# A change to a kernel

A Trainium2 kernel in raw Bass. Each change is traced through the code before it is run; then its result is given, and at the end why.

## The inputs

From the reference program:

~~~python
kernel_name = 'mk_cond_seq_d2_seqx_r2_309a82'
~~~

The reference program's inputs, by name, type and shape:

~~~text
x: float32 [128, 128, 512]
itok_B_0_7: int32 [128]
condB_theta: float32 [128]
condB_phi: float32 [128]
L0_cond_Wi: float32 [8, 512, 2048]
L0_cond_bi: float32 [8, 2048]
L0_cond_Wo: float32 [8, 2048, 512]
L0_cond_bo: float32 [8, 512]
L0_cond_gamma: float32 [8, 512]
L0_cond_beta: float32 [8, 512]
~~~

## The kernel

This version passes the check below. Parts that the changes do not touch are left out, as marked.

~~~python
import concourse.bass as bass
from concourse import mybir
from contextlib import ExitStack
F32 = mybir.dt.float32
F16 = mybir.dt.float16
I32 = mybir.dt.int32
ALU = mybir.AluOpType
ACT = mybir.ActivationFunctionType
AX = mybir.AxisListType
ADD_LANES = bass.bass_isa.ReduceOp.add
P = 128
BANK = 512
LN_EPS = 1e-12
EXP1 = 1 << 23
EXP2 = 1 << 24
SCALE, INVERSE, BOUND = 204, 50, 65
SCALE_F, INVERSE_F = 268, -14
TWO_PI_PARTS = (6.28125, 0.0019350051879882812, 3.0199159819567e-07)
TO_INTEGER = 1.5 * 2.0 ** 23
BELOW_PI = 3.1415925
class Steps:
    def __init__(self, engine, sem):
        self.engine, self.sem, self.n = engine, sem, 0
    def step(self, ins):
        ins.then_inc(self.sem, 1)
        self.n += 1
        self.engine.wait_ge(self.sem, self.n)
    def clear(self):
        self.engine.sem_clear(self.sem)
        self.n = 0
def expert_mlp_rotate_kernel(nc, x, itok, theta, phi, Wi, bi, Wo, bo, gamma, beta, out):
    S, T, H = x.shape
    E, _, I = Wi.shape
    KH, KI = H // P, I // P
    NB = I // BANK
    GC = KI // NB
    Q = 4
    QN = H * I // P // Q
    XB = 5
    WO_SPLIT = 2
    assert T == P and S == P and H == BANK and E % 2 == 0 and NB == Q == KH
    ctx = ExitStack()
    with ctx:
        def sb(name, shape, dt=F32):
            return ctx.enter_context(nc.sbuf_tensor(name, shape, dt))
        def pb(name, shape, dt=F32):
            return ctx.enter_context(nc.psum_tensor(name, shape, dt))
        def sem(name):
            return ctx.enter_context(nc.semaphore(name))
        wi16 = sb("wi16", [P, 2, 2, KH, I], F16)
        wo16 = sb("wo16", [P, 2, 2, KI, H], F16)
        staged = sb("staged", [P, 2, QN])
        bi_all = sb("bi_all", [P, 2, I])
# ... lines 54 to 62 left out
        BATCH, RANK, BUF, EXPERT, BEFORE = 0, S, 2 * S, 3 * S, 3 * S + E
        tok = sb("tok", [P, 7])
        SS, SX, ZS, TM, TB = (tok[:, j:j + 1] for j in range(5))
        HSCALE = [tok[:, j:j + 1] for j in (5, 6)]
        inv = sb("inv", [P, XB, 2])
        ISX, ISH = range(2)
        ex = sb("ex", [P, 2, 4])
        IWI, AWI, NBI, IWO = range(4)
        wscale = sb("wscale", [P, 2])
        ln = sb("ln", [P, 16])
        consts = sb("consts", [P, 6], I32)
        pool_s = sb("pool_s", [P, 4])
        boot_ss = sb("boot_ss", [P, 2 * Q + 2])
        z_ps = pb("z_ps", [P, NB, BANK])
        o_ps = pb("o_ps", [P, 2, BANK])
        r_ps = pb("r_ps", [P, H])
        boot_ps = pb("boot_ps", [P, BANK])
        hid = hT16[:].rearrange("p n a c t -> p (n a c t)").bitcast(F32)
# ... lines 81 to 90 left out
        cols = hid[:, 964:980]
        angle = hid[:, 980:1010]
        spread = hid[:, 1024:1024 + 4 * P]
        turned = hid[:, 1536:1536 + BANK]
        s_idx = sem("s_idx")
        s_angin = sem("s_angin")
        s_iota = sem("s_iota")
# ... lines 98 to 100 left out
        s_ang = sem("s_ang")
        s_sin = sem("s_sin")
        s_less = sem("s_less")
        s_rankp = sem("s_rankp")
        s_onehot = sem("s_onehot")
        s_tabp = sem("s_tabp")
        s_tables = sem("s_tables")
        s_braw = [sem(f"s_braw{i}") for i in range(2 * Q)]
        s_bsq = sem("s_bsq")
        s_bsqp = sem("s_bsqp")
        s_bsum = sem("s_bsum")
        s_bscale = sem("s_bscale")
        s_bhi = sem("s_bhi")
        s_blo = sem("s_blo")
        s_bpool = sem("s_bpool")
        s_bias = [sem(f"s_bias{i}") for i in range(2)]
        s_bgb = [sem(f"s_bgb{i}") for i in range(2)]
        s_bbias = sem("s_bbias")
        s_stage = [sem(f"s_stage{i}") for i in range(2)]
        s_wi = sem("s_wi")
        s_wo = sem("s_wo")
        s_x = [sem(f"s_x{i}") for i in range(2)]
        s_y = sem("s_y")
        s_sq = sem("s_sq")
        s_sx = sem("s_sx")
        s_xT = sem("s_xT")
# ... lines 127 to 140 left out
        block = ctx.enter_context(nc.Block())
        def slot_value(engine, table, s, top, least=0):
            return engine.value_load(tab[0:1, bass.ds(s + table, 1)], min_val=least, max_val=top)
        def pipeline(engine, iteration):
            iteration(1, 1)
            iteration(2, 0)
            with engine.Fori(1, (S - 4) // 2) as i:
                iteration(i * 2 + 1, 1, True)
                iteration(i * 2 + 2, 0, True)
            for s in range(S - 3, S + 2):
                iteration(s, s % 2)
        def there(s, d, inner):
            return inner or 0 <= s + d < S
        def wi_quarter(e, q):
            return Wi[bass.ds(e, 1), q * P:(q + 1) * P, :].rearrange("e p n -> p (e n)")
        def wo_quarter(e, q):
            rows = slice(q * GC * P, (q + 1) * GC * P)
            return Wo[bass.ds(e, 1), rows, :].rearrange("e (c p) n -> p (e c) n", p=P)
        def by_rows(region):
            return region.rearrange("p (c n) -> p c n", n=H)
        def load_bi(queue, e, b, landed):
            queue.dma_start(bi_all[:, b, :], bi[bass.ds(e, 1), :].broadcast_to([P, I])).then_inc(landed, 16)
        def load_bgb(queue, e, b, landed):
            for j, v in enumerate((bo, gamma, beta)):
                queue.dma_start(bgb_all[:, b, j, :], v[bass.ds(e, 1), :].broadcast_to([P, H])).then_inc(landed, 16)
        @block.sync
        def _(sp):
            sp.dma_start(keys_i[:, 0:S], itok.partition_broadcast(P)).then_inc(s_idx, 16)
            sp.dma_start(keys_i[:, S:S + 1], itok.rearrange("(p o) -> p o", o=1)).then_inc(s_idx, 16)
            sp.dma_start(angle[:, 0:1], theta.rearrange("(p o) -> p o", o=1)).then_inc(s_angin, 16)
            sp.dma_start(angle[:, 1:2], phi.rearrange("(p o) -> p o", o=1)).then_inc(s_angin, 16)
            sp.wait_ge(s_tables, 1)
            e0 = slot_value(sp, EXPERT, 0, E - 1)
            raw = wi16[:, 1].rearrange("p a k n -> p (a k n)").bitcast(F32)
            for q in range(Q):
                sp.dma_start(raw[:, q * QN:(q + 1) * QN], wi_quarter(e0, q)).then_inc(s_braw[q], 16)
            load_bi(sp, e0, 0, s_bbias)
            load_bgb(sp, e0, 0, s_bbias)
            def transpose_x(k):
                sp.wait_ge(s_xlo, 1)
                sp.sem_clear(s_xlo)
                sp.dma_start_transpose(xT16[:, k].rearrange("p a k t -> p (a k) t"),
                                       x16[:].rearrange("p a n -> p (a n)")).then_inc(s_xT, 16)
            def transpose_h(n):
                sp.wait_ge(s_hlo[n], 1)
                sp.sem_clear(s_hlo[n])
                sp.dma_start_transpose(hT16[:, n].rearrange("p a c t -> p (a c) t"),
                                       h16[:, n].rearrange("p a t -> p (a t)")).then_inc(s_hT[n], 16)
            def iteration(s, k, inner=False):
                if there(s, -1, inner):
                    transpose_h(NB - 1)
                if there(s, 1, inner):
                    transpose_x(1 - k)
                if there(s, 0, inner):
                    for n in range(NB - 1):
                        transpose_h(n)
            iteration(-1, 1)
            iteration(0, 0)
            pipeline(sp, iteration)
        @block.gpsimd
        def _(pool):
# ... lines 202 to 204 left out
            g.iota(iota_i[:, S:S + 1], [[1, 1]], base=0, channel_multiplier=1)
            for j, c in enumerate((EXP2, EXP1, SCALE * EXP1, INVERSE * EXP1, (INVERSE + 30) * EXP1,
                                   BOUND * EXP1)):
                last = g.memset(consts[:, j:j + 1], c)
            last.then_inc(s_iota, 1)
            def scale_of(ss, scale_out, outs, chain):
                c = consts
                chain.step(g.tensor_tensor(pool_s[:, 1:2].bitcast(I32), ss.bitcast(I32), c[:, 0:1], ALU.divide))
                chain.step(g.tensor_tensor(pool_s[:, 2:3].bitcast(I32), pool_s[:, 1:2].bitcast(I32), c[:, 1:2], ALU.mult))
                t = pool_s[:, 2:3].bitcast(I32)
                if scale_out is not None:
                    chain.step(g.tensor_tensor(scale_out.bitcast(I32), c[:, 2:3], t, ALU.subtract))
                for o, j in outs:
                    chain.step(g.tensor_tensor(o.bitcast(I32), t, c[:, j:j + 1], ALU.add))
            def scales(what, ss, b, chain):
                col = lambda k: ex[:, b, k:k + 1]
                if what == "wi":
                    scale_of(ss, wscale[:, 0:1], [(col(IWI), 3), (col(AWI), 4)], chain)
                elif what == "wo":
                    scale_of(ss, wscale[:, 1:2], [(col(IWO), 3)], chain)
                else:
                    scale_of(ss, None, [(col(NBI), 5)], chain)
            def boot_matrix(m):
                pool.wait_ge(s_bsum, m + 1)
                chain.step(g.partition_all_reduce(pool_s[:, 0:1], boot_ss[:, 2 * Q + m:2 * Q + m + 1], P, ADD_LANES))
                scales(("wi", "wo")[m], pool_s[:, 0:1], 0, chain)
                g.engine_nop().then_inc(s_bscale, 1)
            def boot_bias():
                pool.wait_ge(s_bbias, 64)
                for n in range(NB):
                    piece = bi_all[:, 0, n * BANK:(n + 1) * BANK]
                    chain.step(g.tensor_tensor(y[:] if n else turned, piece, piece, ALU.mult))
                    if n:
                        chain.step(g.tensor_tensor(turned, turned, y[:], ALU.add))
                w = BANK // 2
                while w:
                    chain.step(g.tensor_tensor(turned[:, 0:w], turned[:, 0:w], turned[:, w:2 * w], ALU.add))
                    w //= 2
                scales("bi", turned[:, 0:1], 0, chain)
                g.engine_nop().then_inc(s_bscale, 1)
            PIECE = 512
            def fold(acc):
                w = QN // 2
                while w:
                    chain.step(g.tensor_tensor(acc[:, 0:w], acc[:, 0:w], acc[:, w:2 * w], ALU.add))
                    w //= 2
                return acc[:, 0:1]
            def split(hi, lo, raw, scale):
                chain.step(g.tensor_scalar(hi, raw, scale, 1.0, ALU.mult, ALU.mult))
                chain.step(g.tensor_scalar(raw, raw, scale, 1.0, ALU.mult, ALU.mult))
                chain.step(g.tensor_tensor(lo, raw, hi, ALU.subtract))
            flat = lambda w, b: w[:, b].rearrange("p a k n -> p (a k n)")
            acc0 = flat(wo16, 0).bitcast(F32)[:, Q * QN // 2:Q * QN // 2 + QN]
            first_raw = flat(wi16, 1).bitcast(F32)[:, 0:QN]
            pool.wait_ge(s_braw[0], 16)
            chain.step(g.tensor_tensor(acc0, first_raw, first_raw, ALU.mult))
            chain.step(g.tensor_copy(boot_ss[:, 0:1], fold(acc0)))
            g.engine_nop().then_inc(s_bsqp, 1)
            boot_matrix(0)
            boot_bias()
            boot_matrix(1)
            for q in range(WO_SPLIT, Q):
                pool.wait_ge(s_braw[Q + q], 16)
                for at in range(q * QN, (q + 1) * QN, PIECE):
                    p = slice(at, at + PIECE)
                    split(flat(wo16, 0)[:, p], flat(wo16, 0)[:, Q * QN + at:Q * QN + at + PIECE],
                          flat(wo16, 1).bitcast(F32)[:, p], wscale[:, 1:2])
                g.engine_nop().then_inc(s_bpool, 1)
            pool.wait_ge(s_blo, Q + WO_SPLIT)
            g.engine_nop().then_inc(s_wo, 1)
            def rank(r, b):
                chain.clear()
# ... lines 277 to 279 left out
                def stage(j):
                    m, q = j // (2 * Q), j % Q
                    to = staged[:, j % 2, :]
                    if m == 0:
                        pool.dma_start(to, wi_quarter(e, q)).then_inc(s_stage[j % 2], 16)
                    else:
                        pool.dma_start(by_rows(to), wo_quarter(e, q)).then_inc(s_stage[j % 2], 16)
                def quarter(j):
                    pool.wait_ge(s_stage[j % 2], ((r - 1) * 2 * Q + j // 2 + 1) * 16)
                    return staged[:, j % 2, :]
                def used(j):
                    if j + 2 < 4 * Q:
                        stage(j + 2)
# ... lines 293 to 295 left out
                for m, w in enumerate((wi16, wo16)):
# ... lines 297 to 300 left out
                    for q in range(Q):
                        raw = quarter(j)
                        if j == 0 and not boot:
                            pool.wait_ge(s_res, before)
                        if j == 2 * Q and not boot:
                            pool.wait_ge(s_ln, before)
                        for at in range(0, QN, PIECE):
                            p = slice(at, at + PIECE)
# ... lines 309 to 321 left out
                    if m == 0:
                        pool.wait_ge(s_bias[b], (r + 1) // 2 * 16)
                        chain.step(g.tensor_tensor(acc, bi_all[:, b, :], bi_all[:, b, :], ALU.mult))
                        fold(acc)
# ... lines 326 to 339 left out
        def _(act):
            a = nc.scalar
            chain = Steps(act, s_act)
            def load_x(s, k, b):
                act.dma_start(xbuf[:, bass.ds(s % XB, 1), :].rearrange("p a n -> p (a n)"),
                              x[bass.ds(b, 1), :, :].rearrange("a t n -> t (a n)")).then_inc(s_x[k], 16)
            def x_of(s):
                return xbuf[:, bass.ds(s % XB, 1), :].rearrange("p a n -> p (a n)")
            def fetch_x(s, k):
                b = slot_value(act, BATCH, s, S - 1)
                if not isinstance(s, int) or s >= XB:
                    act.wait_ge(s_res, s - XB + 1)
                load_x(s, k, b)
            def sum_x(s, k):
                act.wait_ge(s_x[k], 16)
                act.sem_clear(s_x[k])
                a.activation(boot_ps[:], x_of(s), ACT.Square, accum_out=SS).then_inc(s_sq, 1)
            def hi_x(s):
                act.wait_ge(s_sx, 1)
                act.sem_clear(s_sx)
                a.activation(x16[:, 0, :], x_of(s), ACT.Copy, scale=SX).then_inc(s_xhi, 1)
            def gelu_bank(s, k, n):
                bank = z_ps[:, n, :]
                act.wait_ge(s_z, s * NB + n + 1)
                a.activation(bank, bank, ACT.Gelu).then_inc(s_gelu, 1)
                act.wait_ge(s_gelu, s * NB + n + 1)
                if not isinstance(s, int) or s >= 1:
                    act.wait_ge(s_hT[n], s * 16)
                a.activation(h16[:, n, 0, :], bank, ACT.Copy, scale=HSCALE[k]).then_inc(s_hhi, 1)
            half = lambda ap, j: ap.rearrange("p (d f) -> p d f", f=4)[:, :, 2 * j:2 * j + 2]
            def turn_own(s):
                for j in range(2):
                    last = a.activation(half(y[:], j), half(r_ps[:], j), ACT.Copy,
                                        scale=rot[:, bass.ds(s, 1), j:j + 1].rearrange("p a n -> p (a n)"))
                last.then_inc(s_turn, 1)
            def store(s):
                b = slot_value(act, BATCH, s, S - 1)
                act.wait_ge(s_done, s + 1)
                act.dma_start(out[bass.ds(b, 1), :, :].rearrange("a t n -> t (a n)"), y[:]).then_inc(s_y, 16)
            def iteration(s, k, inner=False):
                ahead, here, last = there(s, 1, inner), there(s, 0, inner), there(s, -2, inner)
                if ahead:
                    act.wait_ge(s_xT, (s + 1) * 16)
                if here:
                    gelu_bank(s, k, 0)
                if ahead:
                    hi_x(s + 1)
                if there(s, -3, inner):
                    store(s - 3)
                if here:
                    gelu_bank(s, k, 1)
                if there(s, 2, inner):
                    fetch_x(s + 2, k)
                if there(s, -3, inner):
                    act.wait_ge(s_y, (s - 2) * 16)
                if here:
                    gelu_bank(s, k, 2)
                elif last:
                    act.wait_ge(s_ln, s - 1)
                if last:
                    turn_own(s - 2)
                if here:
                    gelu_bank(s, k, 3)
                if there(s, 2, inner):
                    sum_x(s + 2, k)
            raws = [w[:, 1].rearrange("p a k n -> p (a k n)").bitcast(F32) for w in (wi16, wo16)]
            his = [w[:, 0, 0].rearrange("p k n -> p (k n)") for w in (wi16, wo16)]
            drop = his[1].bitcast(F32)[:, 0:QN]
            def squares(m, q):
                act.wait_ge(s_braw[m * Q + q], 16)
                n = m * Q + q
                chain.step(a.activation(drop, raws[m][:, q * QN:(q + 1) * QN], ACT.Square,
                                        accum_out=boot_ss[:, n:n + 1]))
                a.nop().then_inc(s_bsq, 1)
            def hi_parts(m):
                act.wait_ge(s_bscale, (1, 3)[m])
                for q in range((Q, WO_SPLIT)[m]):
                    c = slice(q * QN, (q + 1) * QN)
                    a.activation(his[m][:, c], raws[m][:, c], ACT.Copy,
                                 scale=wscale[:, m:m + 1]).then_inc(s_bhi, 1)
            act.wait_ge(s_tables, 1)
            load_x(0, 0, slot_value(act, BATCH, 0, S - 1))
            act.wait_ge(s_tables, 2)
            e0 = slot_value(act, EXPERT, 0, E - 1)
            fetch_x(1, 1)
            sum_x(0, 0)
            squares(0, 1)
            hi_x(0)
            squares(0, 2)
            squares(0, 3)
            sum_x(1, 1)
            for q in range(Q):
                act.dma_start(by_rows(raws[1][:, q * QN:(q + 1) * QN]),
                              wo_quarter(e0, q)).then_inc(s_braw[Q + q], 16)
            act.wait_ge(s_ang, 1)
            a.activation(angle[:, 20:24], angle[:, 16:20], ACT.Sin).then_inc(s_sin, 1)
            hi_parts(0)
            for q in range(Q):
                squares(1, q)
            iteration(0, 0)
            hi_parts(1)
            pipeline(act, iteration)
            store(S - 1)
            act.wait_ge(s_y, 16 * S)
        @block.vector
        def _(dve):
# ... lines 446 to 448 left out
            step(v.memset(ones, 1.0))
            dve.wait_ge(s_idx, 32)
            dve.wait_ge(s_iota, 1)
            step(v.tensor_copy(keys_e, keys_i))
            step(v.tensor_copy(iota_f, iota_i))
# ... lines 454 to 459 left out
            step(v.tensor_copy(least[:, 1:2], cols[0:1, 5:6]))
            step(v.tensor_scalar(tab[0:1, EXPERT:EXPERT + 1], least[:, 1:2], S.bit_length() - 1, None, ALU.logical_shift_right))
            v.tensor_scalar(tab[0:1, BATCH:BATCH + 1], least[:, 1:2], S - 1, None, ALU.bitwise_and).then_inc(s_tables, 1)
            pos, start, first, rank, fe = (cols[:, j:j + 1] for j in range(5))
            e_col, k_col, i_col = keys_e[:, S:S + 1], keys_k[:, S:S + 1], iota_f[:, S:S + 1]
            step(v.tensor_scalar(less, keys_k[:, 0:S], k_col, None, ALU.is_lt))
            step(v.reduce_sum(pos, less, AX.X))
# ... lines 467 to 470 left out
            step(v.tensor_scalar(onehot, iota_f[:, 0:S], pos, None, ALU.is_equal))
            v.tensor_scalar(less, keys_e[:, 0:S], e_col, None, ALU.is_gt).then_inc(s_less, 1)
            dve.wait_ge(s_rankp, 1)
            step(v.tensor_copy(rank, boot_ps[:, 0:1]))
            step(v.tensor_scalar(onehot_r, iota_f[:, 0:E], rank, None, ALU.is_equal))
            step(v.tensor_scalar(after_r, iota_f[:, 0:E + 1], rank, None, ALU.is_gt))
            v.engine_nop().then_inc(s_onehot, 1)
            dve.wait_ge(s_tabp, 1)
            v.tensor_copy(tab[0:1, BATCH + 1:BATCH + S], boot_ps[0:1, 1:S])
            v.tensor_copy(tab[0:1, EXPERT + 1:EXPERT + E], boot_ps[0:1, 2 * S + 1:2 * S + E])
            v.tensor_copy(tab[0:1, BEFORE:BEFORE + E + 1], boot_ps[0:1, 3 * S:3 * S + E + 1])
            step(v.tensor_copy(tab[0:1, RANK:RANK + S], boot_ps[0:1, S:2 * S]))
            step(v.tensor_scalar(tab[0:1, BUF:BUF + S], tab[0:1, RANK:RANK + S], 1, None, ALU.bitwise_and))
            v.engine_nop().then_inc(s_tables, 1)
            def row(tile, b, cols=slice(None)):
                cols = cols if isinstance(cols, tuple) else (cols,)
                return tile[(slice(None), bass.ds(b, 1), *cols)].rearrange("p a n -> p (a n)")
            def as_int(ap):
                return ap.bitcast(I32)
            def scale_x(s):
                dve.wait_ge(s_sq, s + 1)
                if not isinstance(s, int) or s >= 1:
                    dve.wait_ge(s_xhi, s)
                step(v.tensor_scalar(as_int(TM), as_int(SS), 24, None, ALU.logical_shift_right))
                step(v.tensor_scalar(as_int(row(inv, s % XB, slice(ISX, ISX + 1))), as_int(TM),
                                     float(EXP1), float(INVERSE * EXP1), ALU.mult, ALU.add))
                step(v.tensor_scalar(as_int(SX), as_int(TM), float(-EXP1), float(SCALE * EXP1),
                                     ALU.mult, ALU.add))
                v.engine_nop().then_inc(s_sx, 1)
            def scale_h(s, k, b):
                isx = row(inv, s % XB, slice(ISX, ISX + 1))
                ish = row(inv, s % XB, slice(ISH, ISH + 1))
                of = lambda k: row(ex, b, slice(k, k + 1))
                step(v.tensor_scalar(TB, isx, of(AWI), of(NBI), ALU.mult, ALU.add))
                step(v.tensor_scalar(as_int(TM), as_int(TB), 23, None, ALU.logical_shift_right))
                step(v.tensor_scalar(as_int(HSCALE[k]), as_int(TM), float(-EXP1), float(SCALE_F * EXP1), ALU.mult, ALU.add))
                step(v.tensor_scalar(as_int(ish), as_int(TM), float(EXP1), float(INVERSE_F * EXP1), ALU.mult, ALU.add))
                step(v.tensor_scalar(ZS, isx, of(IWI), None, ALU.mult))
            def z_bank(s, n, b):
                dve.wait_ge(s_g1, s * NB + n + 1)
                hb = slice(n * BANK, (n + 1) * BANK)
                v.scalar_tensor_tensor(out=z_ps[:, n, :], in0=z_ps[:, n, :], scalar=ZS,
                                       in1=row(bi_all, b, hb), op0=ALU.mult, op1=ALU.add).then_inc(s_z, 1)
            def lo_x(s):
                dve.wait_ge(s_xhi, s + 1)
                v.scalar_tensor_tensor(out=x16[:, 1, :], in0=row(xbuf, s % XB), scalar=SX, in1=x16[:, 0, :],
                                       op0=ALU.mult, op1=ALU.subtract).then_inc(s_xlo, 1)
            def lo_group(s, k, n):
                dve.wait_ge(s_hhi, s * NB + n + 1)
                v.scalar_tensor_tensor(out=h16[:, n, 1, :], in0=z_ps[:, n, :], scalar=HSCALE[k], in1=h16[:, n, 0, :],
                                       op0=ALU.mult, op1=ALU.subtract).then_inc(s_hlo[n], 1)
                v.engine_nop().then_inc(s_free, 1)
            os, mean, var, t, rstd = ln[:, 0:1], ln[:, 1:2], ln[:, 2:3], ln[:, 3:4], ln[:, 4:5]
            def residual(s, k, b):
                dve.wait_ge(s_g2, s + 1)
                step(v.tensor_scalar(os, row(inv, s % XB, slice(ISH, ISH + 1)), row(ex, b, slice(IWO, IWO + 1)), None, ALU.mult))
                v.scalar_tensor_tensor(out=r_ps[:], in0=o_ps[:, k, :], scalar=os, in1=row(xbuf, s % XB),
                                       op0=ALU.mult, op1=ALU.add).then_inc(s_res, 1)
            def moments(s, b):
                dve.wait_ge(s_res, s + 1)
                step(v.tensor_tensor(r_ps[:], r_ps[:], row(bgb_all, b, (0, slice(None))), ALU.add))
                step(v.bn_stats(ln[:, 8:14], r_ps[:]))
                step(v.bn_aggr(ln[:, 1:3], ln[:, 8:14]))
                step(v.tensor_scalar(var, var, LN_EPS, None, ALU.add))
            def root():
                step(v.tensor_scalar(as_int(t), as_int(var), 1, None, ALU.logical_shift_right))
                step(v.tensor_scalar(as_int(rstd), as_int(t), -1.0, float(0x5F1FFFF9), ALU.mult, ALU.add))
                step(v.tensor_scalar(t, rstd, rstd, var, ALU.mult, ALU.mult))
                step(v.tensor_scalar(t, t, -0.703952253, 0.703952253 * 2.38924456, ALU.mult, ALU.add))
                step(v.tensor_scalar(rstd, rstd, t, None, ALU.mult))
                step(v.tensor_scalar(t, rstd, rstd, var, ALU.mult, ALU.mult))
                step(v.tensor_scalar(os, t, 0.375, -1.25, ALU.mult, ALU.add))
                step(v.tensor_scalar(t, t, os, 1.875, ALU.mult, ALU.add))
                step(v.tensor_scalar(rstd, rstd, t, None, ALU.mult))
            def normalise(s, b):
                step(v.scalar_tensor_tensor(out=r_ps[:], in0=r_ps[:], scalar=mean, in1=row(bgb_all, b, (1, slice(None))),
                                            op0=ALU.subtract, op1=ALU.mult))
                v.scalar_tensor_tensor(out=r_ps[:], in0=r_ps[:], scalar=rstd, in1=row(bgb_all, b, (2, slice(None))),
                                       op0=ALU.mult, op1=ALU.add).then_inc(s_ln, 1)
            def rotate(s):
                every = lambda ap, j: ap.rearrange("p (d f) -> p f d", f=4)[:, j, :]
                dve.wait_ge(s_turn, s + 1)
                for to, of, sine in ((0, 1, 2), (1, 0, 3), (2, 3, 4), (3, 2, 5)):
                    last = v.scalar_tensor_tensor(out=every(y[:], to), in0=every(r_ps[:], of),
                                                  scalar=row(rot, s, slice(sine, sine + 1)),
                                                  in1=every(y[:], to), op0=ALU.mult, op1=ALU.add)
                last.then_inc(s_done, 1)
            def iteration(s, k, inner=False):
                chain.clear()
                ahead, here = there(s, 1, inner), there(s, 0, inner)
                back, last = there(s, -1, inner), there(s, -2, inner)
                b = r = b2 = None
                if here and not inner and s == 0:
                    b, r = 0, 0
                elif here:
                    b, r = slot_value(dve, BUF, s, 1), slot_value(dve, RANK, s, E - 1)
                if ahead:
                    scale_x(s + 1)
                if last:
                    b2 = slot_value(dve, BUF, s - 2, 1)
                    residual(s - 2, k, b2)
                if here:
                    dve.wait_ge(s_wi, r + 1)
                    scale_h(s, k, b)
                    z_bank(s, 0, b)
                if back:
                    lo_group(s - 1, 1 - k, NB - 1)
                if ahead:
                    lo_x(s + 1)
                if last:
                    moments(s - 2, b2)
                if here:
                    z_bank(s, 1, b)
                    lo_group(s, k, 0)
                if last:
                    root()
                    normalise(s - 2, b2)
                if here:
                    z_bank(s, 2, b)
                    lo_group(s, k, 1)
                    z_bank(s, 3, b)
                    lo_group(s, k, 2)
                if last:
                    rotate(s - 2)
            raws = [w[:, 1].rearrange("p a k n -> p (a k n)").bitcast(F32) for w in (wi16, wo16)]
            his = [w[:, 0, 0].rearrange("p k n -> p (k n)") for w in (wi16, wo16)]
            los = [w[:, 0, 1].rearrange("p k n -> p (k n)") for w in (wi16, wo16)]
            def total(m):
                dve.wait_ge(s_bsq, (Q - 1, 2 * Q - 1)[m])
                if m == 0:
                    dve.wait_ge(s_bsqp, 1)
                step(v.reduce_sum(boot_ss[:, 2 * Q + m:2 * Q + m + 1], boot_ss[:, m * Q:(m + 1) * Q], AX.X))
                v.engine_nop().then_inc(s_bsum, 1)
            def lo_parts(m):
                for q in range((Q, WO_SPLIT)[m]):
                    c = slice(q * QN, (q + 1) * QN)
                    dve.wait_ge(s_bhi, m * Q + q + 1)
                    v.scalar_tensor_tensor(out=los[m][:, c], in0=raws[m][:, c], scalar=wscale[:, m:m + 1],
                                           in1=his[m][:, c], op0=ALU.mult, op1=ALU.subtract).then_inc(s_blo, 1)
                dve.wait_ge(s_blo, (Q, Q + WO_SPLIT)[m])
            scale_x(0)
            lo_x(0)
            dve.wait_ge(s_angin, 32)
            turns, r = angle[:, 4:6], angle[:, 8:10]
            step(v.tensor_scalar(turns, angle[:, 0:2], 1.0 / 6.283185307179586, TO_INTEGER, ALU.mult, ALU.add))
            step(v.tensor_scalar(turns, turns, -TO_INTEGER, None, ALU.add))
            step(v.tensor_copy(r, angle[:, 0:2]))
            for part in TWO_PI_PARTS:
                step(v.scalar_tensor_tensor(out=r, in0=turns, scalar=-part, in1=r, op0=ALU.mult, op1=ALU.add))
            step(v.tensor_scalar(angle[:, 18:20], r, BELOW_PI, -BELOW_PI, ALU.min, ALU.max))
            step(v.scalar_tensor_tensor(out=r, in0=angle[:, 18:20], scalar=-1.0, in1=angle[:, 18:20],
                                        op0=ALU.mult, op1=ALU.max))
            v.tensor_scalar(angle[:, 16:18], r, -1.0, 1.5707963267948966, ALU.mult, ALU.add).then_inc(s_ang, 1)
            total(0)
            dve.wait_ge(s_sin, 1)
            for j in range(4):
                step(v.tensor_copy(spread[:, j * P:(j + 1) * P], angle[:, 20 + j:21 + j].to_broadcast([P, P])))
            v.engine_nop().then_inc(s_onehot, 1)
            lo_parts(0)
            v.engine_nop().then_inc(s_wi, 1)
            dve.wait_ge(s_tabp, 2)
            for col, src, sign in ((0, 0, 1), (1, 1, 1), (2, 2, 1), (3, 2, -1), (4, 3, 1), (5, 3, -1)):
                step(v.tensor_scalar(rot[:, :, col], o_ps[:, 0, src * S:(src + 1) * S], float(sign), None, ALU.mult))
            total(1)
            dve.wait_ge(s_bscale, 2)
            iteration(0, 0)
            lo_parts(1)
            pipeline(dve, iteration)
        @block.tensor
        def _(pe):
            t = nc.tensor
            fe, first, rank = cols[:, 4:5], cols[:, 2:3], cols[:, 3:4]
            pe.wait_ge(s_less, 1)
            t.matmul(boot_ps[:, 0:1], less, first, start=True, stop=True).then_inc(s_rankp, 1)
            pe.wait_ge(s_onehot, 1)
            t.matmul(boot_ps[0:1, 0:S], iota_f[:, S:S + 1], onehot, start=True, stop=True)
            t.matmul(boot_ps[0:1, S:2 * S], rank, onehot, start=True, stop=True)
            t.matmul(boot_ps[0:1, 2 * S:2 * S + E], fe, onehot_r, start=True, stop=True)
            t.matmul(boot_ps[0:1, 3 * S:3 * S + E + 1], ones, after_r, start=True, stop=True).then_inc(s_tabp, 1)
            pe.wait_ge(s_tables, 2)
            PASSES = ((1, 0), (0, 1), (0, 0))
            def first_product_by_quarters():
                for k in range(KH):
                    pe.wait_ge(s_blo, k + 1)
                    for n in range(NB):
                        cs = slice(n * BANK, (n + 1) * BANK)
                        for a, w in PASSES:
                            last = t.matmul(z_ps[:, n, :], xT16[:, 0, a, k, :], wi16[:, 0, w, k, cs],
                                            start=(k == 0 and (a, w) == PASSES[0]),
                                            stop=(k == KH - 1 and (a, w) == PASSES[-1]))
                        if k == KH - 1:
                            last.then_inc(s_g1, 1)
            def first_product(s, j, n, b):
                pe.wait_ge(s_free, (s - 1) * NB + n + 1)
                cs = slice(n * BANK, (n + 1) * BANK)
                for k in range(KH):
                    for a, w in PASSES:
                        last = t.matmul(z_ps[:, n, :], xT16[:, j, a, k, :], wi16[:, bass.ds(b, 1), w, k, cs],
                                        start=(k == 0 and (a, w) == PASSES[0]),
                                        stop=(k == KH - 1 and (a, w) == PASSES[-1]))
                last.then_inc(s_g1, 1)
            def wait_boot_wo(q):
                if q < WO_SPLIT:
                    pe.wait_ge(s_blo, Q + q + 1)
                else:
                    pe.wait_ge(s_bpool, q - WO_SPLIT + 1)
            def second_product(s, j, n, b):
                pe.wait_ge(s_hT[n], (s + 1) * 16)
                for c in range(GC):
                    for a, w in PASSES:
                        last = t.matmul(o_ps[:, j, :], hT16[:, n, a, c, :], wo16[:, bass.ds(b, 1), w, n * GC + c, :],
                                        start=(n == 0 and c == 0 and (a, w) == PASSES[0]),
                                        stop=(n == NB - 1 and c == GC - 1 and (a, w) == PASSES[-1]))
                if n == NB - 1:
                    last.then_inc(s_g2, 1)
            def iteration(s, k, inner=False):
                back, here = there(s, -1, inner), there(s, 0, inner)
                boot = not inner and s == 1
                b = b1 = r1 = None
                if back:
                    b1 = slot_value(pe, BUF, s - 1, 1)
                    if not boot:
                        r1 = slot_value(pe, RANK, s - 1, E - 1)
                if here:
                    b, r = slot_value(pe, BUF, s, 1), slot_value(pe, RANK, s, E - 1)
                    pe.wait_ge(s_xT, (s + 1) * 16)
                    pe.wait_ge(s_wi, r + 1)
                for n in range(NB):
                    if here:
                        first_product(s, k, n, b)
                    if boot:
                        wait_boot_wo(n)
                    elif back and n == 0:
                        pe.wait_ge(s_wo, r1 + 1)
                        if inner or s >= 3:
                            pe.wait_ge(s_res, s - 2)
                    if back:
                        second_product(s - 1, 1 - k, n, b1)
            pe.wait_ge(s_onehot, 2)
            for j in range(4):
                last = t.matmul(o_ps[:, 0, j * S:(j + 1) * S], spread[:, j * P:(j + 1) * P], onehot, start=True, stop=True)
            last.then_inc(s_tabp, 1)
            pe.wait_ge(s_xT, 16)
            first_product_by_quarters()
            pipeline(pe, iteration)
_INS = ["x", "itok_B_0_7", "condB_theta", "condB_phi", "L0_cond_Wi", "L0_cond_bi", "L0_cond_Wo",
        "L0_cond_bo", "L0_cond_gamma", "L0_cond_beta"]
def kernel(**inputs):
    import numpy as np
    import concourse.bacc as bacc
    from concourse import mybir as mb
    from concourse.bass_utils import run_bass_kernel_spmd
    nc = bacc.Bacc("TRN2", target_bir_lowering=False, num_devices=1,
                   dynamic_dma_scratch_size=1024)
    arrays, args = {}, []
    for name in _INS:
        a = np.ascontiguousarray(inputs[name])
        arrays[f"in_{name}"] = a
        args.append(nc.dram_tensor(f"in_{name}", a.shape, mb.dt.from_np(a.dtype), kind="ExternalInput").ap())
    shape = arrays["in_x"].shape
    args.append(nc.dram_tensor("out", shape, mb.dt.float32, kind="ExternalOutput").ap())
    expert_mlp_rotate_kernel(nc, *args)
    result = run_bass_kernel_spmd(nc, [arrays], core_ids=[0])
    return result.results[0]["out"]
~~~

## The check

Each version is built for the chip and then run in the instruction-level simulator with its race detector on. The run must end, and the outputs must be finite and agree with the reference within bounds. A version can fail by a data race, a semaphore race, a deadlock, NaN or inf, wrong values, a read of memory that it has not written, or a refusal by the build. The simulator fills memory that was never written with NaN and refuses most reads of bytes that still belong to an earlier tile.

## Change 1, to the kernel above

~~~diff
--- before.py
+++ after.py
@@ -37,7 +37,6 @@
     Q = 4
     QN = H * I // P // Q
     XB = 5
-    WO_SPLIT = 2
     assert T == P and S == P and H == BANK and E % 2 == 0 and NB == Q == KH
     ctx = ExitStack()
     with ctx:
@@ -72,7 +71,9 @@
         ln = sb("ln", [P, 16])
         consts = sb("consts", [P, 6], I32)
         pool_s = sb("pool_s", [P, 4])
-        boot_ss = sb("boot_ss", [P, 2 * Q + 2])
+        boot_ss = sb("boot_ss", [P, 2 * Q + 3])
+        ones_m = sb("ones_m", [P, P])
+        spare = sb("spare", [P, 1])
         z_ps = pb("z_ps", [P, NB, BANK])
         o_ps = pb("o_ps", [P, 2, BANK])
         r_ps = pb("r_ps", [P, H])
@@ -91,7 +92,6 @@
         cols = hid[:, 964:980]
         angle = hid[:, 980:1010]
         spread = hid[:, 1024:1024 + 4 * P]
-        turned = hid[:, 1536:1536 + BANK]
         s_idx = sem("s_idx")
         s_angin = sem("s_angin")
         s_iota = sem("s_iota")
@@ -107,15 +107,16 @@
         s_tables = sem("s_tables")
         s_braw = [sem(f"s_braw{i}") for i in range(2 * Q)]
         s_bsq = sem("s_bsq")
-        s_bsqp = sem("s_bsqp")
+        s_bsqb = sem("s_bsqb")
         s_bsum = sem("s_bsum")
         s_bscale = sem("s_bscale")
         s_bhi = sem("s_bhi")
         s_blo = sem("s_blo")
-        s_bpool = sem("s_bpool")
+        s_bg2 = sem("s_bg2")
         s_bias = [sem(f"s_bias{i}") for i in range(2)]
         s_bgb = [sem(f"s_bgb{i}") for i in range(2)]
         s_bbias = sem("s_bbias")
+        s_bbgb = sem("s_bbgb")
         s_stage = [sem(f"s_stage{i}") for i in range(2)]
         s_wi = sem("s_wi")
         s_wo = sem("s_wo")
@@ -175,7 +176,10 @@
             for q in range(Q):
                 sp.dma_start(raw[:, q * QN:(q + 1) * QN], wi_quarter(e0, q)).then_inc(s_braw[q], 16)
             load_bi(sp, e0, 0, s_bbias)
-            load_bgb(sp, e0, 0, s_bbias)
+            raw = wo16[:, 1].rearrange("p a k n -> p (a k n)").bitcast(F32)
+            for q in range(Q):
+                sp.dma_start(by_rows(raw[:, q * QN:(q + 1) * QN]), wo_quarter(e0, q)).then_inc(s_braw[Q + q], 16)
+            load_bgb(sp, e0, 0, s_bbgb)
             def transpose_x(k):
                 sp.wait_ge(s_xlo, 1)
                 sp.sem_clear(s_xlo)
@@ -193,6 +197,8 @@
                     transpose_x(1 - k)
                 if there(s, 0, inner):
                     for n in range(NB - 1):
+                        if not inner and s == 1:
+                            sp.wait_ge(s_bg2, n + 1)
                         transpose_h(n)
             iteration(-1, 1)
             iteration(0, 0)
@@ -205,8 +211,8 @@
             g.iota(iota_i[:, S:S + 1], [[1, 1]], base=0, channel_multiplier=1)
             for j, c in enumerate((EXP2, EXP1, SCALE * EXP1, INVERSE * EXP1, (INVERSE + 30) * EXP1,
                                    BOUND * EXP1)):
-                last = g.memset(consts[:, j:j + 1], c)
-            last.then_inc(s_iota, 1)
+                g.memset(consts[:, j:j + 1], c)
+            g.memset(ones_m[:], 1.0).then_inc(s_iota, 1)
             def scale_of(ss, scale_out, outs, chain):
                 c = consts
                 chain.step(g.tensor_tensor(pool_s[:, 1:2].bitcast(I32), ss.bitcast(I32), c[:, 0:1], ALU.divide))
@@ -224,24 +230,6 @@
                     scale_of(ss, wscale[:, 1:2], [(col(IWO), 3)], chain)
                 else:
                     scale_of(ss, None, [(col(NBI), 5)], chain)
-            def boot_matrix(m):
-                pool.wait_ge(s_bsum, m + 1)
-                chain.step(g.partition_all_reduce(pool_s[:, 0:1], boot_ss[:, 2 * Q + m:2 * Q + m + 1], P, ADD_LANES))
-                scales(("wi", "wo")[m], pool_s[:, 0:1], 0, chain)
-                g.engine_nop().then_inc(s_bscale, 1)
-            def boot_bias():
-                pool.wait_ge(s_bbias, 64)
-                for n in range(NB):
-                    piece = bi_all[:, 0, n * BANK:(n + 1) * BANK]
-                    chain.step(g.tensor_tensor(y[:] if n else turned, piece, piece, ALU.mult))
-                    if n:
-                        chain.step(g.tensor_tensor(turned, turned, y[:], ALU.add))
-                w = BANK // 2
-                while w:
-                    chain.step(g.tensor_tensor(turned[:, 0:w], turned[:, 0:w], turned[:, w:2 * w], ALU.add))
-                    w //= 2
-                scales("bi", turned[:, 0:1], 0, chain)
-                g.engine_nop().then_inc(s_bscale, 1)
             PIECE = 512
             def fold(acc):
                 w = QN // 2
@@ -253,24 +241,7 @@
                 chain.step(g.tensor_scalar(hi, raw, scale, 1.0, ALU.mult, ALU.mult))
                 chain.step(g.tensor_scalar(raw, raw, scale, 1.0, ALU.mult, ALU.mult))
                 chain.step(g.tensor_tensor(lo, raw, hi, ALU.subtract))
-            flat = lambda w, b: w[:, b].rearrange("p a k n -> p (a k n)")
-            acc0 = flat(wo16, 0).bitcast(F32)[:, Q * QN // 2:Q * QN // 2 + QN]
-            first_raw = flat(wi16, 1).bitcast(F32)[:, 0:QN]
-            pool.wait_ge(s_braw[0], 16)
-            chain.step(g.tensor_tensor(acc0, first_raw, first_raw, ALU.mult))
-            chain.step(g.tensor_copy(boot_ss[:, 0:1], fold(acc0)))
-            g.engine_nop().then_inc(s_bsqp, 1)
-            boot_matrix(0)
-            boot_bias()
-            boot_matrix(1)
-            for q in range(WO_SPLIT, Q):
-                pool.wait_ge(s_braw[Q + q], 16)
-                for at in range(q * QN, (q + 1) * QN, PIECE):
-                    p = slice(at, at + PIECE)
-                    split(flat(wo16, 0)[:, p], flat(wo16, 0)[:, Q * QN + at:Q * QN + at + PIECE],
-                          flat(wo16, 1).bitcast(F32)[:, p], wscale[:, 1:2])
-                g.engine_nop().then_inc(s_bpool, 1)
-            pool.wait_ge(s_blo, Q + WO_SPLIT)
+            pool.wait_ge(s_blo, 2 * Q)
             g.engine_nop().then_inc(s_wo, 1)
             def rank(r, b):
                 chain.clear()
@@ -411,29 +382,34 @@
                 chain.step(a.activation(drop, raws[m][:, q * QN:(q + 1) * QN], ACT.Square,
                                         accum_out=boot_ss[:, n:n + 1]))
                 a.nop().then_inc(s_bsq, 1)
+            def bias_squares():
+                act.wait_ge(s_bbias, 16)
+                for h in range(2):
+                    chain.step(a.activation(drop[:, 0:I // 2], bi_all[:, 0, h * I // 2:(h + 1) * I // 2], ACT.Square,
+                                            accum_out=boot_ss[:, 2 * Q + 1 + h:2 * Q + 2 + h]))
+                a.nop().then_inc(s_bsqb, 1)
             def hi_parts(m):
-                act.wait_ge(s_bscale, (1, 3)[m])
-                for q in range((Q, WO_SPLIT)[m]):
+                act.wait_ge(s_bscale, m + 1)
+                for q in range(Q):
                     c = slice(q * QN, (q + 1) * QN)
                     a.activation(his[m][:, c], raws[m][:, c], ACT.Copy,
                                  scale=wscale[:, m:m + 1]).then_inc(s_bhi, 1)
             act.wait_ge(s_tables, 1)
             load_x(0, 0, slot_value(act, BATCH, 0, S - 1))
+            act.wait_ge(s_ang, 1)
+            a.activation(angle[:, 20:24], angle[:, 16:20], ACT.Sin).then_inc(s_sin, 1)
+            squares(0, 0)
             act.wait_ge(s_tables, 2)
-            e0 = slot_value(act, EXPERT, 0, E - 1)
-            fetch_x(1, 1)
             sum_x(0, 0)
             squares(0, 1)
+            fetch_x(1, 1)
             hi_x(0)
             squares(0, 2)
             squares(0, 3)
+            chain.step(a.activation(spare[:], boot_ss[:, 0:1], ACT.Gelu))
+            bias_squares()
+            hi_parts(0)
             sum_x(1, 1)
-            for q in range(Q):
-                act.dma_start(by_rows(raws[1][:, q * QN:(q + 1) * QN]),
-                              wo_quarter(e0, q)).then_inc(s_braw[Q + q], 16)
-            act.wait_ge(s_ang, 1)
-            a.activation(angle[:, 20:24], angle[:, 16:20], ACT.Sin).then_inc(s_sin, 1)
-            hi_parts(0)
             for q in range(Q):
                 squares(1, q)
             iteration(0, 0)
@@ -460,6 +436,17 @@
             step(v.tensor_copy(least[:, 1:2], cols[0:1, 5:6]))
             step(v.tensor_scalar(tab[0:1, EXPERT:EXPERT + 1], least[:, 1:2], S.bit_length() - 1, None, ALU.logical_shift_right))
             v.tensor_scalar(tab[0:1, BATCH:BATCH + 1], least[:, 1:2], S - 1, None, ALU.bitwise_and).then_inc(s_tables, 1)
+            dve.wait_ge(s_angin, 32)
+            turns, r = angle[:, 4:6], angle[:, 8:10]
+            step(v.tensor_scalar(turns, angle[:, 0:2], 1.0 / 6.283185307179586, TO_INTEGER, ALU.mult, ALU.add))
+            step(v.tensor_scalar(turns, turns, -TO_INTEGER, None, ALU.add))
+            step(v.tensor_copy(r, angle[:, 0:2]))
+            for part in TWO_PI_PARTS:
+                step(v.scalar_tensor_tensor(out=r, in0=turns, scalar=-part, in1=r, op0=ALU.mult, op1=ALU.add))
+            step(v.tensor_scalar(angle[:, 18:20], r, BELOW_PI, -BELOW_PI, ALU.min, ALU.max))
+            step(v.scalar_tensor_tensor(out=r, in0=angle[:, 18:20], scalar=-1.0, in1=angle[:, 18:20],
+                                        op0=ALU.mult, op1=ALU.max))
+            v.tensor_scalar(angle[:, 16:18], r, -1.0, 1.5707963267948966, ALU.mult, ALU.add).then_inc(s_ang, 1)
             pos, start, first, rank, fe = (cols[:, j:j + 1] for j in range(5))
             e_col, k_col, i_col = keys_e[:, S:S + 1], keys_k[:, S:S + 1], iota_f[:, S:S + 1]
             step(v.tensor_scalar(less, keys_k[:, 0:S], k_col, None, ALU.is_lt))
@@ -573,7 +560,7 @@
                     dve.wait_ge(s_wi, r + 1)
                     scale_h(s, k, b)
                     z_bank(s, 0, b)
-                if back:
+                if back and (inner or s > 1):
                     lo_group(s - 1, 1 - k, NB - 1)
                 if ahead:
                     lo_x(s + 1)
@@ -595,46 +582,50 @@
             raws = [w[:, 1].rearrange("p a k n -> p (a k n)").bitcast(F32) for w in (wi16, wo16)]
             his = [w[:, 0, 0].rearrange("p k n -> p (k n)") for w in (wi16, wo16)]
             los = [w[:, 0, 1].rearrange("p k n -> p (k n)") for w in (wi16, wo16)]
-            def total(m):
-                dve.wait_ge(s_bsq, (Q - 1, 2 * Q - 1)[m])
-                if m == 0:
-                    dve.wait_ge(s_bsqp, 1)
-                step(v.reduce_sum(boot_ss[:, 2 * Q + m:2 * Q + m + 1], boot_ss[:, m * Q:(m + 1) * Q], AX.X))
-                v.engine_nop().then_inc(s_bsum, 1)
+            def exponent(ss):
+                step(v.tensor_scalar(as_int(TM), as_int(ss), 24, None, ALU.logical_shift_right))
+            def matrix_scale(m):
+                dve.wait_ge(s_bsum, m + 1)
+                total = boot_ss[:, 2 * Q:2 * Q + 1]
+                step(v.reduce_sum(total, r_ps[:, m * Q:(m + 1) * Q], AX.X))
+                exponent(total)
+                v.tensor_scalar(as_int(wscale[:, m:m + 1]), as_int(TM), float(-EXP1), float(SCALE * EXP1),
+                                ALU.mult, ALU.add).then_inc(s_bscale, 1)
+                for k, c in (((IWI, INVERSE), (AWI, INVERSE + 30)), ((IWO, INVERSE),))[m]:
+                    step(v.tensor_scalar(as_int(ex[:, 0, k:k + 1]), as_int(TM), float(EXP1), float(c * EXP1),
+                                         ALU.mult, ALU.add))
+            def bias_scale():
+                dve.wait_ge(s_bsqb, 1)
+                total = boot_ss[:, 2 * Q:2 * Q + 1]
+                step(v.reduce_sum(total, boot_ss[:, 2 * Q + 1:2 * Q + 3], AX.X))
+                exponent(total)
+                step(v.tensor_scalar(as_int(ex[:, 0, NBI:NBI + 1]), as_int(TM), float(EXP1), float(BOUND * EXP1),
+                                     ALU.mult, ALU.add))
             def lo_parts(m):
-                for q in range((Q, WO_SPLIT)[m]):
+                dve.wait_ge(s_bscale, m + 1)
+                for q in range(Q):
                     c = slice(q * QN, (q + 1) * QN)
                     dve.wait_ge(s_bhi, m * Q + q + 1)
                     v.scalar_tensor_tensor(out=los[m][:, c], in0=raws[m][:, c], scalar=wscale[:, m:m + 1],
                                            in1=his[m][:, c], op0=ALU.mult, op1=ALU.subtract).then_inc(s_blo, 1)
-                dve.wait_ge(s_blo, (Q, Q + WO_SPLIT)[m])
-            scale_x(0)
-            lo_x(0)
-            dve.wait_ge(s_angin, 32)
-            turns, r = angle[:, 4:6], angle[:, 8:10]
-            step(v.tensor_scalar(turns, angle[:, 0:2], 1.0 / 6.283185307179586, TO_INTEGER, ALU.mult, ALU.add))
-            step(v.tensor_scalar(turns, turns, -TO_INTEGER, None, ALU.add))
-            step(v.tensor_copy(r, angle[:, 0:2]))
-            for part in TWO_PI_PARTS:
-                step(v.scalar_tensor_tensor(out=r, in0=turns, scalar=-part, in1=r, op0=ALU.mult, op1=ALU.add))
-            step(v.tensor_scalar(angle[:, 18:20], r, BELOW_PI, -BELOW_PI, ALU.min, ALU.max))
-            step(v.scalar_tensor_tensor(out=r, in0=angle[:, 18:20], scalar=-1.0, in1=angle[:, 18:20],
-                                        op0=ALU.mult, op1=ALU.max))
-            v.tensor_scalar(angle[:, 16:18], r, -1.0, 1.5707963267948966, ALU.mult, ALU.add).then_inc(s_ang, 1)
-            total(0)
             dve.wait_ge(s_sin, 1)
             for j in range(4):
                 step(v.tensor_copy(spread[:, j * P:(j + 1) * P], angle[:, 20 + j:21 + j].to_broadcast([P, P])))
             v.engine_nop().then_inc(s_onehot, 1)
-            lo_parts(0)
-            v.engine_nop().then_inc(s_wi, 1)
+            scale_x(0)
+            lo_x(0)
             dve.wait_ge(s_tabp, 2)
             for col, src, sign in ((0, 0, 1), (1, 1, 1), (2, 2, 1), (3, 2, -1), (4, 3, 1), (5, 3, -1)):
                 step(v.tensor_scalar(rot[:, :, col], o_ps[:, 0, src * S:(src + 1) * S], float(sign), None, ALU.mult))
-            total(1)
-            dve.wait_ge(s_bscale, 2)
+            matrix_scale(0)
+            lo_parts(0)
+            v.engine_nop().then_inc(s_wi, 1)
+            bias_scale()
             iteration(0, 0)
+            lo_group(0, 0, NB - 1)
+            matrix_scale(1)
             lo_parts(1)
+            dve.wait_ge(s_bbgb, 48)
             pipeline(dve, iteration)
         @block.tensor
         def _(pe):
@@ -669,11 +660,6 @@
                                         start=(k == 0 and (a, w) == PASSES[0]),
                                         stop=(k == KH - 1 and (a, w) == PASSES[-1]))
                 last.then_inc(s_g1, 1)
-            def wait_boot_wo(q):
-                if q < WO_SPLIT:
-                    pe.wait_ge(s_blo, Q + q + 1)
-                else:
-                    pe.wait_ge(s_bpool, q - WO_SPLIT + 1)
             def second_product(s, j, n, b):
                 pe.wait_ge(s_hT[n], (s + 1) * 16)
                 for c in range(GC):
@@ -683,14 +669,12 @@
                                         stop=(n == NB - 1 and c == GC - 1 and (a, w) == PASSES[-1]))
                 if n == NB - 1:
                     last.then_inc(s_g2, 1)
+                return last
             def iteration(s, k, inner=False):
                 back, here = there(s, -1, inner), there(s, 0, inner)
-                boot = not inner and s == 1
                 b = b1 = r1 = None
                 if back:
-                    b1 = slot_value(pe, BUF, s - 1, 1)
-                    if not boot:
-                        r1 = slot_value(pe, RANK, s - 1, E - 1)
+                    b1, r1 = slot_value(pe, BUF, s - 1, 1), slot_value(pe, RANK, s - 1, E - 1)
                 if here:
                     b, r = slot_value(pe, BUF, s, 1), slot_value(pe, RANK, s, E - 1)
                     pe.wait_ge(s_xT, (s + 1) * 16)
@@ -698,21 +682,36 @@
                 for n in range(NB):
                     if here:
                         first_product(s, k, n, b)
-                    if boot:
-                        wait_boot_wo(n)
-                    elif back and n == 0:
+                    if back and n == 0:
                         pe.wait_ge(s_wo, r1 + 1)
                         if inner or s >= 3:
                             pe.wait_ge(s_res, s - 2)
                     if back:
                         second_product(s - 1, 1 - k, n, b1)
+            def first_iteration():
+                b, r = slot_value(pe, BUF, 1, 1), slot_value(pe, RANK, 1, E - 1)
+                pe.wait_ge(s_xT, 32)
+                pe.wait_ge(s_wi, r + 1)
+                for n in range(NB):
+                    first_product(1, 1, n, b)
+                for n in range(NB):
+                    pe.wait_ge(s_blo, Q + n + 1)
+                    last = second_product(0, 0, n, 0)
+                    if n < NB - 1:
+                        last.then_inc(s_bg2, 1)
+            def column_sums(m):
+                pe.wait_ge(s_bsq, (m + 1) * Q)
+                t.matmul(r_ps[:, m * Q:(m + 1) * Q], ones_m[:], boot_ss[:, m * Q:(m + 1) * Q],
+                         start=True, stop=True).then_inc(s_bsum, 1)
             pe.wait_ge(s_onehot, 2)
             for j in range(4):
                 last = t.matmul(o_ps[:, 0, j * S:(j + 1) * S], spread[:, j * P:(j + 1) * P], onehot, start=True, stop=True)
             last.then_inc(s_tabp, 1)
+            column_sums(0)
             pe.wait_ge(s_xT, 16)
             first_product_by_quarters()
-            pipeline(pe, iteration)
+            column_sums(1)
+            pipeline(pe, lambda s, k, inner=False: first_iteration() if not inner and s == 1 else iteration(s, k, inner))
 _INS = ["x", "itok_B_0_7", "condB_theta", "condB_phi", "L0_cond_Wi", "L0_cond_bi", "L0_cond_Wo",
         "L0_cond_bo", "L0_cond_gamma", "L0_cond_beta"]
 def kernel(**inputs):
~~~

### Trace

1. Diff, in order.
- `WO_SPLIT` and `turned` go. `boot_ss` grows to 11 columns; `ones_m` [128,128] and `spare` [128,1] are new.
- Semaphores: `s_bsqp`, `s_bpool` out; `s_bsqb`, `s_bg2`, `s_bbgb` in.
- sp now loads raw Wo into `wo16[:,1]`; bgb lands on `s_bbgb`. At s=1 sp waits `s_bg2` before each of three `transpose_h`.
- pool: all boot arithmetic and `flat` removed; `ones_m` memset carries `s_iota`; waits `s_blo` 8.
- act: Sin moved early, `squares(0,0)`, `bias_squares`, a Gelu into `spare`, `hi_parts` over 4 quarters, Wo loads removed.
- dve: angle work earlier; `matrix_scale`, `bias_scale`; `lo_group(0,0,3)` pulled before the pipeline; final `s_blo` wait gone.
- pe: `column_sums` into `r_ps`, and `first_iteration`.

2. Space. `ones_m` adds 512 bytes per partition, `boot_ss` and `spare` 8. The large buffers (wi16 65536, wo16 65536, staged 16384, bi_all 16384, bgb 12288, xbuf 10240, h16 8192, hT16 8192, rest about 13 KiB) come to roughly 216,000 of 229,376 bytes, less a 1024-byte scratch. Some shapes are in left-out lines and inferred, but growth is half a KiB. PSUM stays 4+2+1+1 = 8 banks.

3. Boot order, hunted for a cycle. sp issues the angle loads before `wait_ge(s_tables, 1)`. dve raises `s_tables` 1, waits `s_angin` 32, raises `s_ang`. act does Sin (`s_sin`), then `squares(0,0)`, then waits `s_tables` 2, which dve and pe reach without act. `sum_x(0,0)` gives `s_sq` 1. dve: `s_sin`, spread, `s_onehot` 2, `scale_x(0)`, then `lo_x(0)` needs `s_xhi` 1. act runs `squares(0,1)`, `fetch_x(1,1)`, `hi_x(0)`, so it arrives. `s_bsq` reaches 4; pe passes `column_sums(0)`; dve gets `s_bsum` 1 and gives `s_bscale` 1. act `hi_parts(0)` follows. No cycle so far.

4. Does `sum_x(0,0)` overwrite `boot_ps` while dve reads tables? It sits after `act.wait_ge(s_tables, 2)`, raised after those copies.

5. Operands of `column_sums`: `ones_m` stationary [128,128], `boot_ss[:, 0:4]` moving, output `r_ps[:, 0:4]` fp32, PSUM, legal. `ones_m` is written by the memset with `s_iota`; dve waits `s_iota`, then raises `s_less`, which pe waits. All four columns are written by `accum_out` inside `chain.step` before the nop that raises `s_bsq`. Ones transposed times the columns gives the sum over partitions on every partition, then `reduce_sum` over four: the matrix total.

6. Bank conflict on `r_ps`: dve reads columns 0:4 in `matrix_scale(0)`, pe writes 4:8 in `column_sums(1)`. The Trainium skill's PSUM page counts by bank and quadrant, so columns do not help. Pe's second write follows `first_product_by_quarters`, which waits `s_blo` 4, raised after the dve read. For m=1 dve waits `s_bsum` 2. Later r_ps writes are dve's own. Closed.

7. Scale arithmetic. Pool had divide by 2^24, times 2^23, then subtract or add. New: shift by 24, then times ±EXP1 plus constant·EXP1. TM ≤ 127 and constants 204, 50, 80, 65 give small multiples of 2^23, exact in fp32. Index map: IWI 50, AWI 80, IWO 50, NBI 65, same as before. The first write to `wscale` has no step but raises `s_bscale`, and `lo_parts` waits it.

8. Bias: `s_bbias` now has one DMA, 16; act waits 16. Halves 0:1024 and 1024:2048 go to columns 9 and 10, inside 11. `drop` is 2048 wide. dve reads `bi_all` in `z_bank` after `s_bsqb`, hence after landing. bgb is first read in `moments`, after `wait_ge(s_bbgb, 48)`, three DMAs of 16.

9. `drop` lies in `wo16[:,0,0]`; the removed pool `acc0` no longer shares it. Its last use is `squares(1,3)`, stepped, before `hi_parts(1)` writes there. Raw Wo goes to `wo16[:,1]`, otherwise first written by pool `rank`, behind `s_blo` 8, where every raw reader is finished.

10. dve `iteration(0,0)`: `scale_x(1)` needs `s_sq` 2; act's `sum_x(1,1)` comes after `hi_parts(0)`, already enabled. SS was read by `scale_x(0)` before `s_sx`, which `hi_x(0)` waited. `z_bank` needs `s_g1`; pe needs `s_blo` 1..4 and `s_xT` 16. Pe then stands at `s_bsq` 8, fed by act's `squares(1,q)` before act's iteration 0. `lo_group(0,0,3)` needs `s_hhi` 4, from act `gelu_bank(0,0,3)`, needing only `s_z` 4. Then `matrix_scale(1)`, `s_bscale` 2, act `hi_parts(1)`, `s_blo` 8.

11. Is group 3 of slot 0 done once? `if back and (inner or s > 1)` skips s=1 only; s=2 handles slot 1. `s_free` reaches 4 and first products of slot 1 wait 1..4.

12. pe `first_iteration`: waits `s_xT` 32 and `s_wi` r+1. If slot 1 has rank 1, that needs pool's rank, behind `s_blo` 8, which needs nothing from this iteration. The inner waits of rank are partly left out; of the shown ones, those on `s_res` and `s_ln` are skipped under `boot`. Then second products wait `s_blo` 5..8 and `s_hT[n]` 16; `s_hT[3]` comes from sp iteration 1's `transpose_h(3)`, placed before the `s_bg2` waits.

13. hT16 overwrite. All slot-1 first products now precede the second products of slot 0, so z availability no longer protects `hT16[:,n]`. sp waits `s_bg2` n+1 for n=0,1,2, raised by the last matmul reading that group; matmuls complete in program order per the TensorE page. For n=3, `lo_group(1,1,3)` follows `z_bank(2,0)`, whose product pe issues after `second_product(0,0,3)`. Held.

14. `s_hlo[3]` clear against the next increment: slot 1's h16 group 3 waits `s_hT[3]` 16, after sp's clear. hid aliases: spread, onehot and angle are last read before dve passes `s_tabp` 2, and `transpose_h` needs later dve groups.

15. o_ps bank 0: dve's rot reads precede `s_blo` 5, which pe waits before overwriting. The missing final `s_blo` wait in `lo_parts(0)`: `s_wi` is raised by `engine_nop`, which travels through the engine queue, and pe itself saw `s_blo` 4.

16. `flat` is removed; whether left-out lines 297-300 or 309-321 name it cannot be read. `split`, `fold`, `PIECE` and `scales` survive for rank.

17. Weighing. No cycle, unordered pair or wrong constant turned up. The riskiest access is the slot-1 transpose over `hT16[:,0..2]`, closed by `sp.wait_ge(s_bg2, n + 1)`; next is the shared `r_ps` bank, closed by `s_blo` 4. The forecast is a pass, with the unseen rank lines as residual risk.

Verdict before the run: it passes the check (chance of passing: 86 in 100).

### Result

The version passed the check. It also gave the right result on a Trainium2 chip.

## Why change 1 passed

A near version failed with a data race:

~~~text
PsumBankConflict: PSUM bank conflict (core 0): Activation WRITE(boot_ps) and the earlier PE WRITE(boot_ps) both use PSUM bank 7, partitions 0-31, and nothing orders them: the earlier instruction is PE instruction #1 and engine Activation is only synchronized with PE instructions through #0.
Prior Instruction I-6000 :  PE Matmult wait:S[s_less]>=1 out=[dt.float32@boot_ps_set:[[512, 128], [1, 1]]] in=[dt.float32@hT16_set+966:[[2048, 128], [1, 1]], dt.float32@hT16_set+660:[[2048, 128], [1, 128]]] start_tensor_calc=True stop_tensor_calc=True tile_size=(128, 128) tile_position=(0, 0)  update:S[s_rankp]++1
[cut]
~~~

From that version to this one:

~~~diff
--- before.py
+++ after.py
@@ -400,7 +400,7 @@
             a.activation(angle[:, 20:24], angle[:, 16:20], ACT.Sin).then_inc(s_sin, 1)
             squares(0, 0)
+            act.wait_ge(s_tables, 2)
             sum_x(0, 0)
             squares(0, 1)
-            act.wait_ge(s_tables, 2)
             fetch_x(1, 1)
             hi_x(0)
~~~

The place most easily broken is act's first write of `boot_ps`. `sum_x(0, 0)` squares a whole slot of x into `boot_ps[:]`, a bank pe also uses for the routing matmuls and dve reads into `tab`. The change moves Sin ahead of `act.wait_ge(s_tables, 2)` and adds `squares(0, 0)` there, but neither touches `boot_ps`; the wait still stands before `sum_x(0, 0)`.

That one wait closes both hazards. dve raises `s_tables` to 2 after `dve.wait_ge(s_rankp, 1)`, `dve.wait_ge(s_tabp, 1)` and its copies out of `boot_ps`, so the rank matmul, the four table matmuls and the reads are all behind it.

The near version put the wait after `squares(0, 1)`. Its message names an Activation write of `boot_ps` against the PE matmul that waits on `s_less` and raises `s_rankp`, both in bank 7, unordered. The part of the message shown does not print the act instruction. In the printed act code only `sum_x` writes `boot_ps`, and `sum_x(0, 0)` is the only such call that the near version runs before the moved wait.

The deciding rule is the checker's, from the message: two engines' accesses to one PSUM bank must be ordered. The skill's PSUM page agrees, per bank and quadrant, and says such a collision raises a hardware error. This version passed the simulator and, separately, gave the right result on a chip; no chip result is given for the near version.

The trace in hindsight. The forecast was right. Step 4 decided it: it quotes `act.wait_ge(s_tables, 2)` as the guard of `boot_ps`. It tests only dve's reads; pe's earlier matmuls, named in the near message, are covered by the same wait because dve passes `s_rankp` 1 and `s_tabp` 1 first.

Step 9 is false in "the removed pool `acc0` no longer shares it". `drop` is fp32 elements 0 to 2047 of `wo16[:,0]`, while `acc0` was 4096 to 6143, in `wo16[:,0,1]`; they never overlapped.

Step 2 inferred some shapes and steps 12 and 16 rest partly on left-out rank lines. The build settles the space total and the missing-name doubt, and the completed run settles the deadlock doubt.

To carry over. When boot work is reordered around a wait, list every engine that reads or writes the PSUM bank used by the first instruction after that wait, scratch outputs included. Check that the wait's increment comes after all of them, not only after the data that the instruction consumes.
